# A change to a kernel

A Trainium2 kernel in Tile for eight cores. Each change is traced through the code before it is run; then its result is given, and at the end why.

## The reference

~~~python
import numpy as np
import jax
import jax.numpy as jnp
def _softmax(x, axis=-1):
    return jax.nn.softmax(x, axis=axis)
def _gelu(x):
    return jax.nn.gelu(x, approximate=True)
def _silu(x):
    return jax.nn.silu(x)
def _sigmoid(x):
    return jax.nn.sigmoid(x)
def _layernorm(x, axis=-1, eps=1e-05):
    m = jnp.mean(x, axis=axis, keepdims=True)
    v = jnp.var(x, axis=axis, keepdims=True)
    return (x - m) / jnp.sqrt(v + eps)
def _scatter_add(tgt, idx, src, axis=0):
    return tgt.at[idx].add(src)
def _segment_sum(src, seg, n):
    return jax.ops.segment_sum(src, seg, n)
kernel_name = 'mk_prb_d1_jaxref_r4_a5c8c1'
def setup_float32(seed: int=0):
    np.random.seed(seed)
    _w = jnp.asarray
    def _L0_attn_setup():
        import jax, jax.numpy as jnp
        import numpy as np
        import math
        NUM_HEADS = 8
        EMB = 256
        HEAD_DIM = 128
        B, T = (1, 1024)
        def sinusoidal_pe(T, d, dtype=jnp.float32):
            pos = jnp.arange(T, dtype=dtype)[:, None]
            inv_freq = jnp.exp(-math.log(10000.0) * jnp.arange(0, d, 2, dtype=dtype) / d)
            ang = pos * inv_freq[None, :]
            pe = jnp.zeros((T, d), dtype=dtype)
            pe = pe.at[:, 0::2].set(jnp.sin(ang))
            pe = pe.at[:, 1::2].set(jnp.cos(ang))
            return pe
        key = jax.random.key(0)
        ks = jax.random.split(key, 6)
        s = lambda fan_in: 1.0 / math.sqrt(fan_in)
        x = jax.random.normal(ks[0], (B, T, EMB), dtype=jnp.float32)
        Wq = jax.random.normal(ks[1], (EMB, NUM_HEADS * HEAD_DIM), dtype=jnp.float32) * s(EMB)
        bq = jax.random.normal(ks[2], (NUM_HEADS * HEAD_DIM,), dtype=jnp.float32) * s(EMB)
        Wkv = jax.random.normal(ks[3], (EMB, 2 * HEAD_DIM), dtype=jnp.float32) * s(EMB)
        bkv = jax.random.normal(ks[4], (2 * HEAD_DIM,), dtype=jnp.float32) * s(EMB)
        Wo = jax.random.normal(ks[5], (NUM_HEADS * HEAD_DIM, EMB), dtype=jnp.float32) * s(NUM_HEADS * HEAD_DIM)
        return {'x': x, 'Wq': Wq, 'bq': bq, 'Wkv': Wkv, 'bkv': bkv, 'Wo': Wo}
    _L0_attn_in = _L0_attn_setup()
    def _L0_ffn_setup():
        import jax, jax.numpy as jnp
        import numpy as np
        DIM = 256
        def _reference_tuple_inner(x, W_r, W_k, W_v, mu_r, mu_k):
            B, T, C = x.shape
            x_prev = jnp.concatenate([jnp.zeros((B, 1, C), x.dtype), x[:, :-1, :]], axis=1)
            xr = mu_r * x + (1.0 - mu_r) * x_prev
            xk = mu_k * x + (1.0 - mu_k) * x_prev
            r = jax.nn.sigmoid(jnp.einsum('btc,dc->btd', xr, W_r))
            k = jnp.einsum('btc,dc->btd', xk, W_k)
            k_act = jnp.square(jax.nn.relu(k))
            out = r * jnp.einsum('btc,dc->btd', k_act, W_v)
            new_state = x[:, -1, :]
            return (out, new_state)
        key = jax.random.key(0)
        ks = jax.random.split(key, 6)
        B, T, C = (8, 512, DIM)
        x = jax.random.normal(ks[0], (B, T, C), dtype=jnp.float32)
        s = 1.0 / np.sqrt(C)
        W_r = jax.random.uniform(ks[1], (C, C), jnp.float32, -s, s)
        W_k = jax.random.uniform(ks[2], (C, C), jnp.float32, -s, s)
        W_v = jax.random.uniform(ks[3], (C, C), jnp.float32, -s, s)
        mu_r = jax.random.uniform(ks[4], (C,), jnp.float32)
        mu_k = jax.random.uniform(ks[5], (C,), jnp.float32)
        return {'x': x, 'W_r': W_r, 'W_k': W_k, 'W_v': W_v, 'mu_r': mu_r, 'mu_k': mu_k}
    _L0_ffn_in = _L0_ffn_setup()
    _d = {'L0_attn_x': _L0_attn_in['x'], 'L0_attn_Wq': _L0_attn_in['Wq'], 'L0_attn_bq': _L0_attn_in['bq'], 'L0_attn_Wkv': _L0_attn_in['Wkv'], 'L0_attn_bkv': _L0_attn_in['bkv'], 'L0_attn_Wo': _L0_attn_in['Wo'], 'L0_ffn_W_r': _L0_ffn_in['W_r'], 'L0_ffn_W_k': _L0_ffn_in['W_k'], 'L0_ffn_W_v': _L0_ffn_in['W_v'], 'L0_ffn_mu_r': _L0_ffn_in['mu_r'], 'L0_ffn_mu_k': _L0_ffn_in['mu_k']}
    _x0 = _d['L0_attn_x']
    _d['L0_attn_x'] = jax.random.normal(jax.random.fold_in(jax.random.key(0), 1), (8, 1024, 256), dtype=_x0.dtype)
    del _x0
    return _d
def reference_float32(L0_attn_x, L0_attn_Wq, L0_attn_bq, L0_attn_Wkv, L0_attn_bkv, L0_attn_Wo, L0_ffn_W_r, L0_ffn_W_k, L0_ffn_W_v, L0_ffn_mu_r, L0_ffn_mu_k):
    def _L0_attn_ref(x, Wq, bq, Wkv, bkv, Wo):
        import jax, jax.numpy as jnp
        import numpy as np
        import math
        NUM_HEADS = 8
        EMB = 256
        HEAD_DIM = 128
        B, T = (1, 1024)
        def sinusoidal_pe(T, d, dtype=jnp.float32):
            pos = jnp.arange(T, dtype=dtype)[:, None]
            inv_freq = jnp.exp(-math.log(10000.0) * jnp.arange(0, d, 2, dtype=dtype) / d)
            ang = pos * inv_freq[None, :]
            pe = jnp.zeros((T, d), dtype=dtype)
            pe = pe.at[:, 0::2].set(jnp.sin(ang))
            pe = pe.at[:, 1::2].set(jnp.cos(ang))
            return pe
        Bsz, Tlen, E = x.shape
        q = (x @ Wq + bq).reshape(Bsz, Tlen, NUM_HEADS, HEAD_DIM)
        kv = x @ Wkv + bkv
        k, v = (kv[..., :HEAD_DIM], kv[..., HEAD_DIM:])
        q = jnp.transpose(q, (0, 2, 1, 3))
        pe = sinusoidal_pe(Tlen, HEAD_DIM, x.dtype)
        q = q + pe[None, None, :, :]
        k = k + pe[None, :, :]
        scale = 1.0 / math.sqrt(HEAD_DIM)
        scores = jnp.einsum('bhqd,bkd->bhqk', q, k) * scale
        causal = jnp.tril(jnp.ones((Tlen, Tlen), dtype=bool))
        scores = jnp.where(causal[None, None, :, :], scores, jnp.finfo(scores.dtype).min)
        probs = jax.nn.softmax(scores, axis=-1)
        attn = jnp.einsum('bhqk,bkd->bhqd', probs, v)
        out = jnp.transpose(attn, (0, 2, 1, 3)).reshape(Bsz, Tlen, NUM_HEADS * HEAD_DIM)
        return out @ Wo
    def _L0_ffn_ref(x, W_r, W_k, W_v, mu_r, mu_k):
        import jax, jax.numpy as jnp
        import numpy as np
        DIM = 256
        def _reference_tuple_inner(x, W_r, W_k, W_v, mu_r, mu_k):
            B, T, C = x.shape
            x_prev = jnp.concatenate([jnp.zeros((B, 1, C), x.dtype), x[:, :-1, :]], axis=1)
            xr = mu_r * x + (1.0 - mu_r) * x_prev
            xk = mu_k * x + (1.0 - mu_k) * x_prev
            r = jax.nn.sigmoid(jnp.einsum('btc,dc->btd', xr, W_r))
            k = jnp.einsum('btc,dc->btd', xk, W_k)
            k_act = jnp.square(jax.nn.relu(k))
            out = r * jnp.einsum('btc,dc->btd', k_act, W_v)
            new_state = x[:, -1, :]
            return (out, new_state)
        return _reference_tuple_inner(x, W_r, W_k, W_v, mu_r, mu_k)[0]
    x = L0_attn_x
    xn = _layernorm(x, axis=-1)
    x = x + _L0_attn_ref(xn, L0_attn_Wq, L0_attn_bq, L0_attn_Wkv, L0_attn_bkv, L0_attn_Wo) + _L0_ffn_ref(xn, L0_ffn_W_r, L0_ffn_W_k, L0_ffn_W_v, L0_ffn_mu_r, L0_ffn_mu_k)
    return x
_drawn_inputs = setup_float32
def setup_float32(seed=0):
    import zlib
    import numpy as np
    out = dict(_drawn_inputs(seed))
    spreads = {}
    factors = {'L0_attn_bq': 4.922, 'L0_ffn_W_r': 3.247, 'L0_ffn_mu_r': 6.534}
    for name, (base, spread) in spreads.items():
        noise = np.random.default_rng([zlib.crc32(name.encode()), seed]).standard_normal(out[name].shape)
        drawn = base * np.exp(spread * noise) if base else spread * noise
        out[name] = jnp.asarray(drawn.astype(out[name].dtype))
    for name, factor in factors.items():
        out[name] = (out[name] * factor).astype(out[name].dtype)
    return out
def setup_inputs():
    return {k: jnp.asarray(v).astype(jnp.bfloat16) for k, v in setup_float32(0).items()}
def reference(**inputs):
    out = reference_float32(**{k: v.astype(jnp.float32) for k, v in inputs.items()})
    return jax.tree.map(lambda v: v.astype(jnp.bfloat16), out)
~~~

## The kernel

This version passes the check below. Lines that stand in the diff are not repeated here, as marked.

~~~python
import math
import numpy as np
import concourse.bass as bass
import concourse.tile as tile
from concourse import mybir
from concourse.kernels.custom_comms.operand import get_peer_info
from concourse.kernels.custom_comms.mesh import tile_mesh_allgather_device
from concourse.libnrt import ArmIdentity
BF16 = mybir.dt.bfloat16
I32 = mybir.dt.int32
F32 = mybir.dt.float32
ACTF = mybir.ActivationFunctionType
ALU = mybir.AluOpType
PE, ACT, DVE, POOL, SP = (
    mybir.EngineType.PE,
    mybir.EngineType.Activation,
    mybir.EngineType.DVE,
    mybir.EngineType.Pool,
    mybir.EngineType.SP,
)
T, E, H, D = 1024, 256, 8, 128
NT = T // 128
SCALE = 1.0 / math.sqrt(D)
# ... lines 24 to 30 stand in the diff
    pos = np.arange(T, dtype=np.float32)[:, None]
    inv = np.exp(-math.log(10000.0) * np.arange(0, D, 2, dtype=np.float32) / D).astype(np.float32)
    ang = pos * inv[None, :]
    pe = np.zeros((T, D), np.float32)
    pe[:, 0::2] = np.sin(ang)
    pe[:, 1::2] = np.cos(ang)
    return np.ascontiguousarray(pe.T)
def _core_table():
    arms = [ArmIdentity(k, n=512) for k in range(512)]
    return {(a.pa.node_id, a.logical % 128): a.pa for a in arms}
def kernel(tc: tile.TileContext, ins: dict, outs: list) -> None:
    import ml_dtypes
    nc = tc.nc
    out = outs[0]
    x = ins["L0_attn_x"][0]
    cores = _core_table()
    pe_np = _pe_table().astype(ml_dtypes.bfloat16)
    pe_dram = nc.inline_tensor(pe_np, name="pe_table")
    from contextlib import ExitStack
# ... lines 50 to 89 stand in the diff
        nc.vector.memset(vaug[:, :, D : D + 1], 1.0)
# ... lines 91 to 101 stand in the diff
        mv = cst.tile([128, NT, 2], F32, name="mv")
        rstd = cst.tile([128, NT], F32, name="rstd")
        kT = cst.tile([128, T], BF16, name="kT")
# ... lines 105 to 139 stand in the diff
                for c in range(2):
                    nc.tensor.matmul(
                        pv[:, i, :], xT[:, c, 1 + t * 128 : 1 + (t + 1) * 128], wkv[:, c, D : 2 * D],
                        start=c == 0, stop=c == 1,
                    )
            nc.vector.tensor_tensor(
                vaug[:, hf * 4 : hf * 4 + 4, 0:D], pv[:], bv[:].unsqueeze(1).to_broadcast([128, 4, D]), ALU.add
            )
        def q_half(hf, h):
            cs = slice(hf * 512, (hf + 1) * 512)
            pq = ps_m.tile([128, 512], F32, name="m")
            for c in range(2):
                nc.tensor.matmul(
# ... lines 153 to 159 stand in the diff
                for c in range(2):
                    nc.tensor.transpose(
                        pt[:, c, do * 128 : (do + 1) * 128], wffn[:, i, do, c * 128 : (c + 1) * 128], ident[:]
                    )
            if i == 2:
# ... lines 165 to 171 stand in the diff
            nc.gpsimd.tensor_tensor(d[:], xT[:, :, 1 + a : 513 + a], xT[:, :, a : 512 + a], ALU.subtract)
            res = []
            for i in range(2):
# ... lines 175 to 269 stand in the diff
            ne = wrk.tile([128, NT * H], BF16, name="ne", bufs=1)
            nc.vector.tensor_tensor(ne[:], recs[:], cl[:], ALU.not_equal)
            pc = ps_m.tile([128, NT * H], F32, name="m")
            nc.tensor.matmul(pc[:], ones[:], ne[:], start=True, stop=True)
            with nc.allow_low_precision("row counts are small integers"):
                nc.vector.tensor_reduce(out=flag[:], in_=pc[:], axis=mybir.AxisListType.X, op=ALU.max)
            cc.remote_dma_broadcast_einops(
                flags[:], flag[:], remote_sem=cc.sems[len(SENDS)], repeat="R p f -> S p R f"
            )
        def safe_path():
            mask = cst.tile([128, 1920], F32, name="sf_mask")
            nc.gpsimd.memset(mask[:], 0.0)
            nc.gpsimd.affine_select(
                out=mask[:], in_=mask[:], pattern=[[-1, 1920]], compare_op=ALU.is_ge,
                fill=-1e30, base=896, channel_multiplier=1,
            )
            mine_all = cst.tile([128, NT * E], BF16, name="sf_mine")
            every = cst.tile([128, 8, NT * E], BF16, name="sf_every")
            with tc.For_i(0, NT, 1) as qi:
                with tc.For_i(0, H, 1) as hi:
                    sc = cst.tile([128, T], F32, name="sf_sc")
                    for c in range(2):
                        ps = ps_m.tile([128, 512], F32, name="m")
                        nc.tensor.matmul(
                            ps[:], qT[:, bass.ds(hi, 1), bass.ds(qi * 128, 128)].rearrange("p a b -> p (a b)"),
                            kT[:, c * 512 : (c + 1) * 512], start=True, stop=True,
                        )
                        nc.vector.tensor_tensor(
                            sc[:, c * 512 : (c + 1) * 512], ps[:],
                            mask[:, bass.ds(896 + c * 512 - qi * 128, 512)], ALU.add,
                        )
                    mx = cst.tile([128, 1], F32, name="sf_mx")
                    nc.vector.tensor_reduce(out=mx[:], in_=sc[:], axis=mybir.AxisListType.X, op=ALU.max)
                    nc.vector.tensor_scalar(mx[:], mx[:], -SCALE, None, ALU.mult)
                    pr = cst.tile([128, T], BF16, name="sf_p")
                    den = cst.tile([128, 1], F32, name="sf_den")
                    nc.scalar.activation(pr[:], sc[:], ACTF.Exp, bias=mx[:], scale=SCALE, accum_out=den[:])
                    nc.vector.reciprocal(den[:], den[:])
                    tp = ps_m.tile([128, NT, 128], BF16, name="m")
                    for j in range(NT):
                        nc.tensor.transpose(tp[:, j, :], pr[:, j * 128 : (j + 1) * 128], ident[:])
                    pT = cst.tile([128, NT, 128], BF16, name="sf_pT")
                    nc.vector.tensor_copy(pT[:], tp[:])
                    o = ps_m.tile([128, D], F32, name="m")
                    for j in range(NT):
                        nc.tensor.matmul(o[:], pT[:, j, :], vaug[:, j, 0:D], start=j == 0, stop=j == NT - 1)
                    on = cst.tile([128, D], BF16, name="sf_on")
                    nc.vector.tensor_scalar(on[:], o[:], den[:], None, ALU.mult)
                    to = ps_m.tile([128, 128], BF16, name="m")
                    nc.tensor.transpose(to[:], on[:], ident[:])
                    oT = cst.tile([128, 128], BF16, name="sf_oT")
                    nc.vector.tensor_copy(oT[:], to[:])
                    po = ps_m.tile([128, E], F32, name="m")
                    nc.tensor.matmul(
                        po[:], oT[:], wo[:, bass.ds(hi, 1), :].rearrange("p a b -> p (a b)"), start=True, stop=True
                    )
                    yq = y[:, bass.ds(qi, 1), :].rearrange("p a b -> p (a b)")
                    nc.vector.tensor_tensor(yq, yq, po[:], ALU.add)
            nc.vector.tensor_copy(mine_all[:], y[:].rearrange("p a b -> p (a b)"))
            tile_mesh_allgather_device(
                tc, every[:], mine_all[:], "R p f -> S p R f", replica_groups=[list(range(8))]
            )
            for t in range(NT):
                nc.sync.dma_start(
                    out=out.rearrange("b (t p) e -> p b t e", p=128)[:, :, t, :],
                    in_=every[:, :, t * E : (t + 1) * E],
                )
        with tc.collective(
# ... lines 338 to 344 stand in the diff
                    me = cores[(arm.pa.node_id, arm.logical % 128)]
                    if rank == 0:
                        total = 0
                        for r in range(1, 8):
                            src = cores[(arm.pa.node_id, base + r)]
# ... lines 350 to 357 stand in the diff
                            recv[i][:, rank, :], mine[i][:], remote_sem=cc.sems[i],
                            pid=info.peer_pid, routing_id=info.peer_routing_id,
# ... lines 360 to 410 stand in the diff
            nc.vector.tensor_reduce(out=any_bad[:], in_=flags[:, :, 0], axis=mybir.AxisListType.X, op=ALU.max)
        bad = nc.values_load(any_bad[0:1, 0:1])
        with tc.If(bad > 0, preferred_fallthrough_block=False):
            safe_path()
~~~

## The check

Each version is built for the chip and then run in the instruction-level simulator with its race detector on. The run must end, and the outputs must be finite and agree with the reference within bounds. A version can fail by a data race, a semaphore race, a deadlock, NaN or inf, wrong values, a read of memory that it has not written, or a refusal by the build. The simulator fills memory that was never written with NaN and refuses most reads of bytes that still belong to an earlier tile. Tile gives a tile its slot at its first write; tiles of one tag take their slots in the order in which the code first writes them, while other ready work may be reordered; a deadlock over slots is found when the kernel is built. The race detector takes semaphore waits and drains, with what follows from them, as order. Queue order serves between TensorE's matmuls and transposes, except in the row-tile case below; on another engine it does not order a compute instruction's write after an earlier compute instruction's read, whatever the distance. It also counts as data races, when nothing orders them, two engines on one PSUM bank and 32-partition quadrant, reads included; two matmuls from different row tiles of one tiling mode into one bank and quadrant; and two Pool instructions in which different Q7 cores both read or both write the same 16 partitions, the cores being counted from each operand's start partition. A wait on an engine's compute instruction covers its earlier compute instructions. Most reads of SBUF or PSUM bytes last written under another tensor's name are refused, padding included.

## Change 1, to the kernel above

~~~diff
--- before.py
+++ after.py
@@ -24,7 +24,8 @@
 EPS = 1e-5
 HGROUPS = [(0, 3), (3, 3), (6, 2)]
 REC_LO, REC_HI = 1e-25, 1e25
-SENDS = [(0, 2), (2, 2), (4, 2), (6, 1), (7, 1)]
+ORDER = [1, 2, 3, 4, 5, 6, 7, 0]
+SENDS = [(1, 2), (3, 2), (5, 2), (7, 1), (0, 1)]
 def input_shard_spec():
     return {"L0_attn_x": (("core_a", "core_b", "hbm"), None, None)}
 def _pe_table():
@@ -50,40 +51,45 @@
     with ExitStack() as es:
         cst = es.enter_context(tc.sbuf_pool(name="cst", bufs=1))
         wrk = es.enter_context(tc.sbuf_pool(name="wrk", bufs=2))
-        pts = es.enter_context(tc.sbuf_pool(name="pts", bufs=6))
+        pts = es.enter_context(tc.sbuf_pool(name="pts", bufs=8))
         ps_s = es.enter_context(tc.psum_pool(name="ps_s", bufs=2))
         ps_o = es.enter_context(tc.psum_pool(name="ps_o", bufs=2))
         ps_m = es.enter_context(tc.psum_pool(name="ps_m", bufs=2))
         x_sb = cst.tile([128, NT, E], BF16, name="x_sb")
         xr_ = x.rearrange("(t p) e -> p t e", p=128)
-        nc.sync.dma_start(out=x_sb[:, 0:4, :], in_=xr_[:, 0:4, :])
         wkv = cst.tile([128, 2, 256], BF16, name="wkv")
-        nc.scalar.dma_start(out=wkv[:], in_=ins["L0_attn_Wkv"].rearrange("(c p) n -> p c n", p=128))
         wq = cst.tile([128, 2, H * D], BF16, name="wq")
-        nc.scalar.dma_start(out=wq[:], in_=ins["L0_attn_Wq"].rearrange("(c p) n -> p c n", p=128))
         pe = cst.tile([128, T], BF16, name="pe")
+        rows = cst.tile([16, 128], BF16, name="rows")
+        bv = cst.tile([128, D], BF16, name="bv")
+        wffn = cst.tile([128, 3, 2, 256], BF16, name="wffn")
+        wo = cst.tile([128, H, E], BF16, name="wo")
+        nc.sync.dma_start(out=x_sb[:, 0:2, :], in_=xr_[:, 0:2, :])
+        nc.scalar.dma_start(out=x_sb[:, 2:4, :], in_=xr_[:, 2:4, :])
+        nc.sync.dma_start(out=wkv[:], in_=ins["L0_attn_Wkv"].rearrange("(c p) n -> p c n", p=128))
+        nc.scalar.dma_start(out=rows[0:8, :], in_=ins["L0_attn_bq"].rearrange("(h d) -> h d", d=D))
         nc.sync.dma_start(out=pe[:], in_=pe_dram[:, :])
+        nc.scalar.dma_start(out=rows[8:10, :], in_=ins["L0_attn_bkv"].rearrange("(c d) -> c d", d=D))
+        nc.sync.dma_start(out=wq[:], in_=ins["L0_attn_Wq"].rearrange("(c p) n -> p c n", p=128))
+        nc.scalar.dma_start(out=rows[10:12, :], in_=ins["L0_ffn_mu_r"].rearrange("(c d) -> c d", d=128))
         nc.sync.dma_start(out=x_sb[:, 4:8, :], in_=xr_[:, 4:8, :])
-        bq = cst.tile([128, H], BF16, name="bq")
-        nc.gpsimd.dma_start(out=bq[:], in_=ins["L0_attn_bq"].rearrange("(h d) -> d h", d=D))
-        bkv = cst.tile([128, 2], BF16, name="bkv")
-        nc.gpsimd.dma_start(out=bkv[:], in_=ins["L0_attn_bkv"].rearrange("(c d) -> d c", d=D))
-        bv = cst.tile([128, D], BF16, name="bv")
-        nc.gpsimd.dma_start(out=bv[:], in_=ins["L0_attn_bkv"][D : 2 * D].partition_broadcast(128))
-        mu = cst.tile([128, 2, 2], BF16, name="mu")
-        nc.gpsimd.dma_start(out=mu[:, 0, :], in_=ins["L0_ffn_mu_r"].rearrange("(c d) -> d c", d=128))
-        nc.gpsimd.dma_start(out=mu[:, 1, :], in_=ins["L0_ffn_mu_k"].rearrange("(c d) -> d c", d=128))
-        wffn = cst.tile([128, 3, 2, 256], BF16, name="wffn")
+        nc.scalar.dma_start(out=rows[12:14, :], in_=ins["L0_ffn_mu_k"].rearrange("(c d) -> c d", d=128))
         for i, nme in enumerate(("L0_ffn_W_r", "L0_ffn_W_k", "L0_ffn_W_v")):
             nc.sync.dma_start(out=wffn[:, i], in_=ins[nme].rearrange("(c p) n -> p c n", p=128))
-        wo = cst.tile([128, H, E], BF16, name="wo")
         nc.sync.dma_start(out=wo[:], in_=ins["L0_attn_Wo"].rearrange("(h d) e -> d h e", d=D))
+        ones = cst.tile([128, 128], BF16, name="ones")
+        nc.vector.memset(ones[:], 1.0)
+        mhalf = cst.tile([128, 2], F32, name="mhalf")
+        nc.gpsimd.memset(mhalf[:], -0.5)
+        warm = cst.tile([128, 512], BF16, name="warm")
+        nc.vector.memset(warm[:], 0.0)
+        nc.vector.memset(rows[:], 0.0)
         ident = cst.tile([128, 128], BF16, name="ident")
-        nc.gpsimd.memset(ident[:], 1.0)
         nc.gpsimd.affine_select(
-            out=ident[:], in_=ident[:], pattern=[[-1, 128]], compare_op=ALU.is_equal,
+            out=ident[:], in_=ones[:], pattern=[[-1, 128]], compare_op=ALU.is_equal,
             fill=0.0, base=0, channel_multiplier=1,
         )
+        nc.gpsimd.dma_start(out=bv[:], in_=ins["L0_attn_bkv"][D : 2 * D].partition_broadcast(128))
         xT = cst.tile([128, 2, T + 2], BF16, name="xT")
         nc.vector.memset(xT[:, :, 0:1], 0.0)
         vaug = cst.tile([128, NT, D + 1], BF16, name="vaug")
@@ -91,11 +97,9 @@
         recv = []
         for i, (q0, n) in enumerate(SENDS):
             r = cst.tile([128, 8, n * E], BF16, name=f"recv{i}")
-            nc.gpsimd.memset(r[:].bitcast(F32), 0.0)
+            (nc.vector if i < 2 else nc.gpsimd).memset(r[:].bitcast(F32), 0.0)
             recv.append(r)
         recs = cst.tile([128, NT * H], F32, name="recs")
-        ones = cst.tile([128, 128], BF16, name="ones")
-        nc.vector.memset(ones[:], 1.0)
         flag = cst.tile([128, 1], I32, name="flag")
         flags = cst.tile([128, 8, 1], I32, name="flags")
         mine = [cst.tile([128, n * E], BF16, name=f"mine{i}") for i, (q0, n) in enumerate(SENDS)]
@@ -105,35 +109,48 @@
         qT = cst.tile([128, H, T], BF16, name="qT")
         y = cst.tile([128, NT, E], F32, name="y")
         wT = cst.tile([128, 3, 2, 256], BF16, name="wT")
-        def ln_half(hf):
-            t0 = hf * 4
-            for t in range(t0, t0 + 4):
+        cols = cst.tile([128, 16], F32, name="cols")
+        def warm_up(n):
+            pw = ps_m.tile([128, 512], F32, name="m")
+            for _ in range(n):
+                nc.tensor.matmul(pw[:], warm[:, 0:128], warm[:], start=True, stop=True)
+        def ln_stats(t0):
+            for t in (t0, t0 + 1):
                 st = wrk.tile([128, 6], F32, name="st", bufs=4)
                 nc.vector.bn_stats(out=st[:], in_=x_sb[:, t, :])
                 nc.vector.bn_aggr(out=mv[:, t, :], in_=st[:])
-            lv = wrk.tile([128, 4], F32, name="lv")
-            nc.vector.tensor_scalar(lv[:], mv[:, t0 : t0 + 4, 1], EPS, None, ALU.add)
-            nc.scalar.activation(lv[:], lv[:], ACTF.Ln)
-            nc.scalar.activation(rstd[:, t0 : t0 + 4], lv[:], ACTF.Exp, scale=-0.5)
-            pt = ps_m.tile([128, 2, 512], BF16, name="m")
-            for t in range(t0, t0 + 4):
-                xn = wrk.tile([128, E], BF16, name="xn", bufs=4)
+            ve = wrk.tile([128, 2], F32, name="ve")
+            nc.gpsimd.tensor_scalar(ve[:], mv[:, t0 : t0 + 2, 1], EPS, None, ALU.add)
+            nc.gpsimd.tensor_tensor(rstd[:, t0 : t0 + 2], ve[:], mhalf[:], ALU.pow)
+            res = []
+            for t in (t0, t0 + 1):
+                xn = wrk.tile([128, E], BF16, name="xn", bufs=8)
                 nc.vector.tensor_scalar(
                     xn[:], x_sb[:, t, :], mv[:, t, 0:1], rstd[:, t : t + 1], ALU.subtract, ALU.mult
                 )
+                res.append(xn)
+            return res
+        def ln_transpose(t0, xns):
+            pt = ps_m.tile([128, 2, 256], BF16, name="m")
+            for i, xn in enumerate(xns):
                 for c in range(2):
                     nc.tensor.transpose(
-                        pt[:, c, (t - t0) * 128 : (t - t0 + 1) * 128], xn[:, c * 128 : (c + 1) * 128], ident[:]
-                    )
-            nc.scalar.copy(out=xT[:, :, 1 + hf * 512 : 1 + (hf + 1) * 512], in_=pt[:])
-        def kv_half(hf):
+                        pt[:, c, i * 128 : (i + 1) * 128], xn[:, c * 128 : (c + 1) * 128], ident[:]
+                    )
+            nc.scalar.copy(out=xT[:, :, 1 + t0 * 128 : 1 + (t0 + 2) * 128], in_=pt[:])
+        def bias_cols():
+            pt = ps_m.tile([128, 16], BF16, name="m")
+            nc.tensor.transpose(pt[:], rows[:], ident[0:16, 0:16])
+            nc.scalar.copy(out=cols[:], in_=pt[:])
+        def k_half(hf):
             cs = slice(hf * 512, (hf + 1) * 512)
             pk = ps_m.tile([128, 512], F32, name="m")
             for c in range(2):
                 nc.tensor.matmul(
                     pk[:], wkv[:, c, 0:D], xT[:, c, 1 + hf * 512 : 1 + (hf + 1) * 512], start=c == 0, stop=c == 1
                 )
-            nc.vector.scalar_tensor_tensor(kT[:, cs], pk[:], bkv[:, 0:1], pe[:, cs], ALU.add, ALU.add)
+            nc.vector.scalar_tensor_tensor(kT[:, cs], pk[:], cols[:, 8:9], pe[:, cs], ALU.add, ALU.add)
+        def v_half(hf):
             pv = ps_m.tile([128, 4, D], F32, name="m")
             for i in range(4):
                 t = hf * 4 + i
@@ -153,7 +170,7 @@
                     pq[:], wq[:, c, h * D : (h + 1) * D], xT[:, c, 1 + hf * 512 : 1 + (hf + 1) * 512],
                     start=c == 0, stop=c == 1,
                 )
-            nc.vector.scalar_tensor_tensor(qT[:, h, cs], pq[:], bq[:, h : h + 1], pe[:, cs], ALU.add, ALU.add)
+            nc.vector.scalar_tensor_tensor(qT[:, h, cs], pq[:], cols[:, h : h + 1], pe[:, cs], ALU.add, ALU.add)
         def w_transpose(i):
             pt = ps_m.tile([128, 2, 256], BF16, name="m")
             for do in range(2):
@@ -165,7 +182,7 @@
                 nc.scalar.mul(out=wT[:, i], in_=pt[:], mul=0.5)
             else:
                 nc.scalar.copy(out=wT[:, i], in_=pt[:])
-        mixes = {}
+        mixes, kacts, tanhs = {}, {}, {}
         def mix(hf):
             a = hf * 512
             d = wrk.tile([128, 2, 512], BF16, name="dx")
@@ -175,95 +192,47 @@
                 m = wrk.tile([128, 2, 512], BF16, name=f"mix{i}")
                 for c in range(2):
                     nc.vector.scalar_tensor_tensor(
-                        m[:, c, :], d[:, c, :], mu[:, i, c : c + 1], xT[:, c, a : 512 + a], ALU.mult, ALU.add
+                        m[:, c, :], d[:, c, :], cols[:, 10 + 2 * i + c : 11 + 2 * i + c],
+                        xT[:, c, a : 512 + a], ALU.mult, ALU.add,
                     )
                 res.append(m)
             mixes[hf] = res
-        def ffn_half(hf):
-            xr, xk = mixes[hf]
-            ka = wrk.tile([128, 2, 512], BF16, name="ka")
-            for dc in range(2):
-                pk = ps_m.tile([128, 512], F32, name="m")
+            kacts[hf] = wrk.tile([128, 2, 512], BF16, name="ka")
+        def ffn_k(hf, dc):
+            xk, ka = mixes[hf][1], kacts[hf]
+            pk = ps_m.tile([128, 512], F32, name="m")
+            for c in range(2):
+                nc.tensor.matmul(
+                    pk[:], wT[:, 1, c, dc * 128 : (dc + 1) * 128], xk[:, c, :], start=c == 0, stop=c == 1
+                )
+            rk = wrk.tile([128, 512], BF16, name="rk")
+            nc.scalar.activation(rk[:], pk[:], ACTF.Relu)
+            nc.gpsimd.tensor_tensor(ka[:, dc, :], rk[:], rk[:], ALU.mult)
+        def ffn_r(hf, tp):
+            xr = mixes[hf][0]
+            pr = ps_m.tile([128, 2, E], F32, name="m")
+            for i in range(2):
+                tt = tp * 2 + i
                 for c in range(2):
                     nc.tensor.matmul(
-                        pk[:], wT[:, 1, c, dc * 128 : (dc + 1) * 128], xk[:, c, :], start=c == 0, stop=c == 1
-                    )
-                rk = wrk.tile([128, 512], BF16, name="rk")
-                nc.scalar.activation(rk[:], pk[:], ACTF.Relu)
-                nc.gpsimd.tensor_tensor(ka[:, dc, :], rk[:], rk[:], ALU.mult)
-            for tp in range(2):
-                pr = ps_m.tile([128, 2, E], F32, name="m")
-                for i in range(2):
-                    tt = tp * 2 + i
-                    for c in range(2):
-                        nc.tensor.matmul(
-                            pr[:, i, :], xr[:, c, tt * 128 : (tt + 1) * 128], wT[:, 0, c, :], start=c == 0, stop=c == 1
-                        )
-                th = wrk.tile([128, 2, E], BF16, name="th")
-                nc.scalar.activation(th[:], pr[:], ACTF.Tanh, scale=0.5)
-                pv = ps_m.tile([128, 2, E], F32, name="m")
-                for i in range(2):
-                    tt = tp * 2 + i
-                    for c in range(2):
-                        nc.tensor.matmul(
-                            pv[:, i, :], ka[:, c, tt * 128 : (tt + 1) * 128], wT[:, 2, c, :], start=c == 0, stop=c == 1
-                        )
-                tg = hf * 4 + tp * 2
-                nc.vector.scalar_tensor_tensor(y[:, tg : tg + 2, :], th[:], 1.0, pv[:], ALU.add, ALU.mult)
-                nc.gpsimd.tensor_tensor(y[:, tg : tg + 2, :], y[:, tg : tg + 2, :], x_sb[:, tg : tg + 2, :], ALU.add)
+                        pr[:, i, :], xr[:, c, tt * 128 : (tt + 1) * 128], wT[:, 0, c, :], start=c == 0, stop=c == 1
+                    )
+            th = wrk.tile([128, 2, E], BF16, name="th", bufs=4)
+            nc.scalar.activation(th[:], pr[:], ACTF.Tanh, scale=0.5)
+            tanhs[hf, tp] = th
+        def ffn_v(hf, tp):
+            ka, th = kacts[hf], tanhs[hf, tp]
+            pv = ps_m.tile([128, 2, E], F32, name="m")
+            for i in range(2):
+                tt = tp * 2 + i
+                for c in range(2):
+                    nc.tensor.matmul(
+                        pv[:, i, :], ka[:, c, tt * 128 : (tt + 1) * 128], wT[:, 2, c, :], start=c == 0, stop=c == 1
+                    )
+            tg = hf * 4 + tp * 2
+            nc.vector.scalar_tensor_tensor(y[:, tg : tg + 2, :], th[:], 1.0, pv[:], ALU.add, ALU.mult)
+            nc.gpsimd.tensor_tensor(y[:, tg : tg + 2, :], y[:, tg : tg + 2, :], x_sb[:, tg : tg + 2, :], ALU.add)
         zero_reg = nc.gpsimd.to_reg(0.0)
-        ots = {}
-        def attn(qt):
-            OT = wrk.tile([128, H, 128], BF16, name="OT", bufs=3)
-            nj = qt + 1
-            for h0, nh in HGROUPS:
-                o = ps_o.tile([128, 3, D + 1], F32, name="o")
-                first = True
-                for j0 in range(0, nj, 2):
-                    jn = min(2, nj - j0)
-                    s = ps_s.tile([128, 2, 512], F32, name="s")
-                    for jj in range(jn):
-                        j = j0 + jj
-                        nc.tensor.matmul(
-                            s[:, jj, 0 : nh * 128], kT[:, j * 128 : (j + 1) * 128],
-                            qT[:, h0 : h0 + nh, qt * 128 : (qt + 1) * 128], start=True, stop=True,
-                        )
-                    p = pts.tile([128, 2, 3 * 128], BF16, name="p")
-                    nc.scalar.activation(p[:, 0:jn, 0 : nh * 128], s[:, 0:jn, 0 : nh * 128], ACTF.Exp, scale=SCALE)
-                    if j0 + jn == nj:
-                        dg = p[:, jn - 1, 0 : nh * 128]
-                        nc.gpsimd.affine_select(
-                            out=dg, in_=dg, pattern=[[0, nh], [1, 128]], compare_op=ALU.is_ge,
-                            fill=zero_reg, base=0, channel_multiplier=-1,
-                        )
-                    for jj in range(jn):
-                        j = j0 + jj
-                        for hh in range(nh):
-                            nc.tensor.matmul(
-                                o[:, hh, :], p[:, jj, hh * 128 : (hh + 1) * 128], vaug[:, j, :],
-                                start=first, stop=j == nj - 1, skip_group_check=True,
-                            )
-                            first = False
-                rec = recs[:, qt * H + h0 : qt * H + h0 + nh]
-                nc.vector.reciprocal(rec, o[:, 0:nh, D])
-                on = wrk.tile([128, 3, D], BF16, name="on", bufs=3)
-                nc.vector.tensor_tensor(
-                    on[:, 0:nh, :], o[:, 0:nh, 0:D], rec.unsqueeze(2).to_broadcast([128, nh, D]), ALU.mult
-                )
-                pt = ps_m.tile([128, 3, 128], BF16, name="m")
-                for hh in range(nh):
-                    nc.tensor.transpose(pt[:, hh, :], on[:, hh, :], ident[:])
-                nc.vector.tensor_copy(OT[:, h0 : h0 + nh, :], pt[:, 0:nh, :])
-            ots[qt] = OT
-        def fin(qt):
-            OT = ots[qt]
-            po = ps_m.tile([128, E], F32, name="m")
-            for h in range(H):
-                nc.tensor.matmul(po[:], OT[:, h, :], wo[:, h, :], start=h == 0, stop=h == H - 1)
-            for i, (q0, n) in enumerate(SENDS):
-                if q0 <= qt < q0 + n:
-                    k = qt - q0
-                    nc.vector.tensor_tensor(mine[i][:, k * E : (k + 1) * E], po[:], y[:, qt, :], ALU.add)
         def check_rows():
             cl = wrk.tile([128, NT * H], F32, name="cl", bufs=1)
             nc.vector.tensor_scalar(cl[:], recs[:], REC_LO, REC_HI, ALU.max, ALU.min)
@@ -338,7 +307,8 @@
             replica_groups=[list(range(8))], shared_outs=[r[:] for r in recv] + [flags[:]], sems=len(SENDS) + 1
         ) as cc:
             def send(i):
-                q0, n = SENDS[i]
+                if i < len(SENDS):
+                    q0, n = SENDS[i]
                 for arm in tc.SwitchCoreId([POOL]):
                     rank = arm.logical % 8
                     base = arm.logical % 128 - rank
@@ -350,8 +320,9 @@
                             total += bin(get_peer_info(src, me).peer_dma_mask).count("1")
                         if i == 0:
                             cc.wait_entry_barrier(synchronizes=[])
-                        cc.wait_inc(cc.sems[i], total, acquire=[recv[i][:]])
-                    else:
+                        else:
+                            cc.wait_inc(cc.sems[i - 1], total, acquire=[recv[i - 1][:]])
+                    elif i < len(SENDS):
                         tgt = cores[(arm.pa.node_id, base)]
                         info = get_peer_info(me, tgt)
                         cc.remote_dma(
@@ -360,51 +331,178 @@
                             dma_engine_mask=info.peer_dma_mask,
                         )
                 ov = out.rearrange("b (t p) e -> p b t e", p=128)
-                nc.sync.dma_start(
-                    out=ov[:, 0, q0 : q0 + n, :], in_=mine[i][:].rearrange("p (t e) -> p t e", t=n)
-                )
-                for t in range(n):
+                if i < len(SENDS):
                     nc.sync.dma_start(
-                        out=ov[:, 1:8, q0 + t, :], in_=recv[i][:, 1:8, t * E : (t + 1) * E]
-                    )
-            ln_half(0)
-            kv_half(0)
-            for h in range(H):
-                q_half(0, h)
-            ln_half(1)
-            attn(0)
-            kv_half(1)
+                        out=ov[:, 0, q0 : q0 + n, :], in_=mine[i][:].rearrange("p (t e) -> p t e", t=n)
+                    )
+                if i > 0:
+                    q0, n = SENDS[i - 1]
+                    for t in range(n):
+                        nc.sync.dma_start(
+                            out=ov[:, 1:8, q0 + t, :], in_=recv[i - 1][:, 1:8, t * E : (t + 1) * E]
+                        )
+            fill = []
+            done = set()
+            def run(key):
+                if key in done:
+                    return 0
+                done.add(key)
+                for dep in tasks[key][2]:
+                    run(dep)
+                tasks[key][0]()
+                return tasks[key][1]
+            tasks = {}
+            def task(key, cost, fn, deps=()):
+                tasks[key] = (fn, cost, list(deps))
+            xns = {}
+            for hf in range(2):
+                x01, x23 = hf * 4, hf * 4 + 2
+                for t0 in (x01, x23):
+                    task(("x", t0), 512, lambda t0=t0: (xns.__setitem__(t0, ln_stats(t0)), ln_transpose(t0, xns[t0])))
+                task(("k", hf), 1024, lambda hf=hf: k_half(hf), [("x", x01), ("x", x23)])
+                task(("v", hf), 1024, lambda hf=hf: v_half(hf), [("x", x01), ("x", x23)])
+                for h in range(H):
+                    task(("q", hf, h), 1024, lambda hf=hf, h=h: q_half(hf, h), [("x", x01), ("x", x23)])
+                task(("mix", hf), 0, lambda hf=hf: mix(hf), [("x", x01), ("x", x23)])
+                for dc in range(2):
+                    task(("fk", hf, dc), 1024, lambda hf=hf, dc=dc: ffn_k(hf, dc), [("w", 1), ("mix", hf)])
+                for tp in range(2):
+                    task(("fr", hf, tp), 1024, lambda hf=hf, tp=tp: ffn_r(hf, tp), [("w", 0), ("mix", hf)])
+                    task(
+                        ("fv", hf, tp), 1024, lambda hf=hf, tp=tp: ffn_v(hf, tp),
+                        [("w", 2), ("fk", hf, 0), ("fk", hf, 1), ("fr", hf, tp)],
+                    )
             for i in range(3):
-                w_transpose(i)
-            mix(0)
-            attn(1)
-            ffn_half(0)
-            fin(0)
-            fin(1)
-            send(0)
-            attn(2)
-            for h in range(4):
-                q_half(1, h)
-            fin(2)
-            attn(3)
-            for h in range(4, 8):
-                q_half(1, h)
-            fin(3)
-            send(1)
-            mix(1)
-            attn(4)
-            ffn_half(1)
-            fin(4)
-            attn(5)
-            fin(5)
-            send(2)
-            attn(6)
-            fin(6)
-            send(3)
-            attn(7)
+                task(("w", i), 512, lambda i=i: w_transpose(i))
+            task("cols", 16, bias_cols)
+            ffn = lambda hf: [("fk", hf, 0), ("fk", hf, 1), ("fr", hf, 0), ("fr", hf, 1), ("fv", hf, 0), ("fv", hf, 1)]
+            plan = {
+                1: [("q", 0, h) for h in range(3, 8)] + [("x", 4), ("x", 6)],
+                2: [("k", 1), ("v", 1), ("w", 1), ("w", 0), ("w", 2), ("mix", 0)] + [("q", 1, h) for h in range(0, 2)],
+                3: ffn(0) + [("q", 1, h) for h in range(2, 8)],
+                4: [("mix", 1)],
+                5: ffn(1)[:3],
+                6: ffn(1)[3:],
+                7: [],
+                0: [],
+            }
+            S_units, PV_units = [], []
+            for qt in ORDER:
+                nj = qt + 1
+                js = [list(range(j, min(j + 2, nj))) for j in range(0, nj, 2)]
+                for g in range(len(HGROUPS)):
+                    us = [(qt, g, tuple(j)) for j in js]
+                    S_units += [us[-1]] + us[:-1]
+                    PV_units += us
+            ptile, otile, ots, onts, pos = {}, {}, {}, {}, [0]
+            post = []
+            def emit_s(u):
+                qt, g, js = u
+                h0, nh = HGROUPS[g]
+                hf = qt // 4
+                for h in range(h0, h0 + nh):
+                    pos[0] += run(("q", hf, h))
+                for j in js:
+                    pos[0] += run(("k", j // 4))
+                s = ps_s.tile([128, 2, 512], F32, name="s")
+                p = pts.tile([128, 2, 3 * 128], BF16, name="p")
+                n, jn = nh * 128, len(js)
+                for jj, j in enumerate(js):
+                    nc.tensor.matmul(
+                        s[:, jj, 0:n], kT[:, j * 128 : (j + 1) * 128],
+                        qT[:, h0 : h0 + nh, qt * 128 : (qt + 1) * 128], start=True, stop=True,
+                    )
+                nc.scalar.activation(p[:, 0:jn, 0:n], s[:, 0:jn, 0:n], ACTF.Exp, scale=SCALE)
+                if js[-1] == qt:
+                    dg = p[:, jn - 1, 0:n]
+                    nc.gpsimd.affine_select(
+                        out=dg, in_=dg, pattern=[[0, nh], [1, 128]], compare_op=ALU.is_ge,
+                        fill=zero_reg, base=0, channel_multiplier=-1,
+                    )
+                ptile[u] = p
+                pos[0] += jn * n
+            def emit_pv(u):
+                qt, g, js = u
+                h0, nh = HGROUPS[g]
+                for j in js:
+                    pos[0] += run(("v", j // 4))
+                if js[0] == 0:
+                    otile[qt, g] = ps_o.tile([128, 3, D + 1], F32, name="o")
+                o, p = otile[qt, g], ptile.pop(u)
+                for jj, j in enumerate(js):
+                    for hh in range(nh):
+                        nc.tensor.matmul(
+                            o[:, hh, :], p[:, jj, hh * 128 : (hh + 1) * 128], vaug[:, j, :],
+                            start=j == 0 and hh == 0, stop=j == qt, skip_group_check=True,
+                        )
+                pos[0] += len(js) * nh * 129
+                if js[-1] == qt:
+                    rec = recs[:, qt * H + h0 : qt * H + h0 + nh]
+                    nc.vector.reciprocal(rec, o[:, 0:nh, D])
+                    on = wrk.tile([128, 3, D], BF16, name="on", bufs=3)
+                    nc.vector.tensor_tensor(
+                        on[:, 0:nh, :], o[:, 0:nh, 0:D], rec.unsqueeze(2).to_broadcast([128, nh, D]), ALU.mult
+                    )
+                    onts[qt, g] = on
+                    post.append((pos[0] + 1800, lambda: transpose_o(qt, g)))
+            def transpose_o(qt, g):
+                h0, nh = HGROUPS[g]
+                if g == 0:
+                    ots[qt] = wrk.tile([128, H, 128], BF16, name="OT", bufs=3)
+                OT, on = ots[qt], onts.pop((qt, g))
+                pt = ps_m.tile([128, 3, 128], BF16, name="m")
+                for hh in range(nh):
+                    nc.tensor.transpose(pt[:, hh, :], on[:, hh, :], ident[:])
+                nc.vector.tensor_copy(OT[:, h0 : h0 + nh, :], pt[:, 0:nh, :])
+                pos[0] += nh * 128
+                if g == len(HGROUPS) - 1:
+                    post.append((pos[0] + 1000, lambda: fin(qt)))
+            def fin(qt):
+                OT = ots[qt]
+                po = ps_m.tile([128, E], F32, name="m")
+                for h in range(H):
+                    nc.tensor.matmul(po[:], OT[:, h, :], wo[:, h, :], start=h == 0, stop=h == H - 1)
+                pos[0] += H * E
+                run(("fv", qt // 4, 0)), run(("fv", qt // 4, 1))
+                for i, (q0, n) in enumerate(SENDS):
+                    if q0 <= qt < q0 + n:
+                        k = qt - q0
+                        nc.vector.tensor_tensor(mine[i][:, k * E : (k + 1) * E], po[:], y[:, qt, :], ALU.add)
+                        sent[i] = sent.get(i, 0) + 1
+                        if sent[i] == n:
+                            send(i)
+            sent = {}
+            def drain_post(force=False):
+                while post and (force or post[0][0] <= pos[0]):
+                    post.pop(0)[1]()
+            with tc.manual_schedule(engines={PE}):
+                warm_up(8)
+                run(("x", 0))
+                run(("x", 2))
+                run("cols")
+                run(("k", 0))
+                run(("v", 0))
+                for h in range(3):
+                    run(("q", 0, h))
+                LA = 3
+                si = 0
+                seg_units = {qt: [u for u in PV_units if u[0] == qt] for qt in ORDER}
+                for qt in ORDER:
+                    items = list(plan[qt])
+                    us = seg_units[qt]
+                    for n, u in enumerate(us):
+                        k = PV_units.index(u)
+                        while si < min(len(S_units), k + LA + 1):
+                            emit_s(S_units[si])
+                            si += 1
+                        drain_post()
+                        want = (len(plan[qt]) * (n + 1) + len(us) - 1) // len(us)
+                        while len(plan[qt]) - len(items) < want:
+                            pos[0] += run(items.pop(0))
+                        emit_pv(u)
+                drain_post(True)
             check_rows()
-            fin(7)
-            send(4)
+            send(len(SENDS))
             cc.wait_inc(cc.sems[len(SENDS)], 16, acquire=[flags[:]])
         any_bad = cst.tile([128, 1], I32, name="any_bad")
         with nc.allow_low_precision("integer maximum of row counts"):
~~~

### Trace

1. Hunks, in order.
- Constants: `ORDER` and new `SENDS`, starts 1, 3, 5, 7, 0 with lengths 2, 2, 2, 1, 1.
- Loads: `pts` goes to 8 bufs. `bq`, `bkv` and `mu` give way to `rows` [16,128], loaded by four ACT-queue DMAs. `ones`, `mhalf`, `warm`, `rows` get memsets; `ident` is selected from `ones`.
- `recv` memsets are split between DVE and Pool.
- LayerNorm in pairs of row tiles, rstd by `ALU.pow` on Pool; `bias_cols` makes `cols` [128,16]; k and v are split.
- `q_half` and `mix` take biases from `cols`.
- FFN is split into `ffn_k`, `ffn_r`, `ffn_v`; old `attn` and `fin` go.
- `send(i)` waits for send i-1.
- A task planner drives S units, PV units, transposes and fin under `manual_schedule(engines={PE})`.

2. `SENDS` cover. The indices are 1-2, 3-4, 5-6, 7, 0: all eight row tiles once. `mine[i]` and `recv[i]` have n*E columns. `if q0 <= qt < q0 + n` maps qt=2 to i=0, k=1, and qt=0 to i=4, k=0. The counts agree.

3. Who writes `rows`, and in what order? In code order:
`nc.scalar.dma_start(out=rows[0:8, :], in_=ins["L0_attn_bq"]...)`, then rows 8:10 (bkv), 10:12 (mu_r), 12:14 (mu_k). After these, and after the `wffn` and `wo` loads, stands
`nc.vector.memset(rows[:], 0.0)`.
The memset covers all 16 partitions, the 14 loaded ones included. Rows 14 and 15 need it, since the 16-row transpose reads them.
Does anything reload `rows` later? The printed code has no further write: the next DMA is `out=bv[:]`. The next access is `nc.tensor.transpose(pt[:], rows[:], ident[0:16, 0:16])`.
Tile takes write-after-write order from the traced order, so the DVE memset waits for the four DMAs and then overwrites them. No race results; the order is definite and in the harmful direction. At the transpose all 16 rows are 0.0.

4. Where the zeros go. `nc.scalar.copy(out=cols[:], in_=pt[:])` gives `cols` = 0 everywhere.
- `q_half` adds `cols[:, h:h+1]` = 0 instead of bq.
- `k_half` adds `cols[:, 8:9]` = 0 instead of the key bias. That term adds q·b to every key of a query row, which softmax cancels, so it alone would be harmless.
- `mix` uses `cols[:, 10+2*i+c : 11+2*i+c]`: columns 10, 11 for mu_r and 12, 13 for mu_k, in the right places but 0. Then m = d*0 + x_prev, so xr and xk both equal x_prev.
- `bv` is loaded separately and survives.

5. Is this finite, and is it large? Normalised rows, zeros and finite weights give finite results. The reference has mu_r uniform times 6.534, W_r times 3.247 and mu_k in 0..1. With x_prev alone, the gate's argument and the squared ReLU come from a different row mix, so the FFN term is nearly unrelated to the right one. A rough size: k has a spread near 0.6, its squared ReLU is a few tenths, and W_v over 256 channels gives about 0.2 before the gate; an error of order 0.1 on outputs of order 1, over every row. The missing bq (spread about 0.3) also tilts attention. The bounds are not printed, but this is far beyond bf16 rounding.

6. Does a build refusal or deadlock come first? PSUM: `s` is 2 banks by 2 bufs, `o` 1548 bytes so 1 bank by 2, `m` at most one bank by 2: eight banks, as available. SBUF growth: pts 2*1536, warm 1024, xn 4*512, th 2*1024, about 8 KiB. A rough total of the visible tiles is near 190 KiB against about 208, so space is not near the limit.

7. `pts` slots. LA=3: at PV unit k the S units up to k+3 are emitted. The diagonal unit comes first in S and last of at most four in PV. At S index k+3 a slot is wanted; the PVs of the tiles up to index k-5 are at most k-2, already issued, so at most seven earlier tiles still await their PV. No cycle. At k=0, S units 0..3 are the three qt=1 groups and (2,0,(2,)); `emit_s` runs the missing heads itself.

8. `on` has 3 bufs. At the tail, (7,2), (0,0), (0,1) are untransposed when (0,2) is written: the PV units (0,0) and (0,1) add only 387+387 positions, below 1800. The write of `on` (0,2) waits for the transpose of (7,2), which `drain_post(True)` issues next on PE and which needs only its own `on` and an `m` slot. It does not need (0,2), so this frees itself.

9. `fin` holds `po` while `run(("fv", ...))` may take more `m` tiles. In `fin(1)` these could include fk, fr and fv. Each has one `m` tile, evacuated before the next must enter; slots come from a free pool, so the remaining slot serves in turn. `ka` and the `th` tiles (4 bufs) last until `ffn_v`, within their bufs. No cycle appears.

10. PV accumulation. Start is set once, at `j == 0 and hh == 0`, in a bank holding three heads. The Trainium skill says a first matmul clears the bits of the whole bank and quadrants, so the other heads' first matmuls overwrite. PV order begins with j=0; the rotated order touches S only. Sound.

11. Operands. Pool's `tensor_scalar` and `pow` touch only SBUF. `pt[:]` of [128,16] and the 16x16 identity fit the transpose of 16 partitions. `ident` reads `ones` after its memset. The lambdas bind locals `qt`, `g` per call.

12. Communication. Rank 0 waits `cc.sems[i-1]` before reading `recv[i-1]`, for i=1..5; the last call `send(5)` covers sems[4]. Sender i still raises sems[i]. `flags` keeps sems[5] with 16. The collective header is partly left out; nothing printed shows a second increment.

13. Weighing. The certain fault on every schedule is the memset of `rows` after its loads: it zeroes bq, mu_r and mu_k without a race, a NaN or a build error. The deadlock suspicions (the tail `on` tile, `po` held in `fin`) are only residual. The forecast is a run that ends with finite but wrong outputs.

Verdict before the run: it gives wrong values (chance of passing: 4 in 100).

### Result

The version gave wrong values.

~~~text
AssertionError: relative error 1.561954e-01 > 2e-2
assert 0.15619541168933465 < 0.02
~~~

## Trying a fix

Step 3 of the trace found this fault: `nc.vector.memset(rows[:], 0.0)` follows the four loads of `rows`. The 0.156 relative error against 2e-2 fits the zeroed query biases and mix factors of step 4. The zeros must come before the loads.

~~~diff
--- before.py
+++ after.py
@@ -62,4 +62,5 @@
         pe = cst.tile([128, T], BF16, name="pe")
         rows = cst.tile([16, 128], BF16, name="rows")
+        nc.vector.memset(rows[:], 0.0)
         bv = cst.tile([128, D], BF16, name="bv")
         wffn = cst.tile([128, 3, 2, 256], BF16, name="wffn")
@@ -84,5 +85,4 @@
         warm = cst.tile([128, 512], BF16, name="warm")
         nc.vector.memset(warm[:], 0.0)
-        nc.vector.memset(rows[:], 0.0)
         ident = cst.tile([128, 128], BF16, name="ident")
         nc.gpsimd.affine_select(
~~~

With the memset first, each load waits for it and overwrites its own rows; only rows 14 and 15 stay zero, so the transpose reads 16 written rows and `cols` holds the true biases and factors. No tile is added and space is unchanged. The four loads now wait on the Vector engine, which waits for nothing of theirs. A smaller numerical fault hidden by the first remains possible, but none is visible. Chance of passing: 90 in 100.

The patched version passed the check.

The pass confirms that the order of the memset and the loads was the whole fault that the check saw; the patched version was not run on a chip. The patch cures it and keeps the packed `rows`. Its price is an order: the four small loads now wait for the memset. Dropping the memset and narrowing the transpose and the copy to the 14 loaded rows would be another place to mend.

## Why change 1 failed

Tile orders two writes of the same bytes as the code writes them, so the later one stands, and ordered semaphores protect no value. Before the change `bq`, `bkv` and `mu` were filled whole by their loads, with no clearing memset to misplace.

A chip would be harmed by the failing version too: the semaphores enforce the same order, and the biases and mix factors in `cols` are zero there as well (not run).

The trace in hindsight. The forecast was right. Step 3 decided it, and steps 4 and 5 carried the zeros to the outputs. Recounted and holding: columns 10 to 13 for mu, 387 + 387 = 774 below 1800, eight PSUM banks.

Step 5's sizes and step 6's "near 190 KiB" were estimates; the results settle that the build accepted the space and that the error exceeds the bound. The deadlock doubts of steps 7, 8 and 9 are settled too, since the failing run reached the comparison and the patched version passed; step 9's "slots come from a free pool" was argued without following each tile.

Step 12 wrongly says that the collective header is partly left out: the listing prints `with tc.collective(` and the diff's context prints the rest, with `shared_outs=[r[:] for r in recv] + [flags[:]], sems=len(SENDS) + 1`, so the six semaphores it counts on are in print.

To carry over. When a change adds a clearing memset over bytes that loads also fill, check that it stands before those loads in the code: Tile keeps the traced write order, so a later memset silently erases the loaded data.
